# A change to a kernel

A Trainium2 kernel in raw Bass for eight cores. Each change is traced through the code before it is run; then its result is given, and at the end why.

## The inputs

The reference program's inputs, by name, type and shape, before any split over the cores:

~~~text
L0_attn_x: float32 [8, 2048, 1024]
L0_attn_W_in: float32 [1024, 3072]
L0_attn_b_in: float32 [3072]
L0_attn_k0: float32 [1, 1024, 128]
L0_attn_k1: float32 [1, 1024, 128]
L0_attn_gamma: float32 [1024]
L0_attn_beta: float32 [1024]
L0_attn_W_out: float32 [1024, 1024]
L0_attn_b_out: float32 [1024]
L0_ffn_enc_W: float32 [1024, 2048]
L0_ffn_enc_b: float32 [2048]
L0_ffn_s2c_W: float32 [2048, 64]
L0_ffn_s2c_b: float32 [64]
L0_ffn_rW1: float32 [64, 64]
L0_ffn_rb1: float32 [64]
L0_ffn_rW2: float32 [64, 8]
L0_ffn_rb2: float32 [8]
L0_ffn_We1: float32 [8, 64, 1024]
L0_ffn_be1: float32 [8, 1024]
L0_ffn_We2: float32 [8, 1024, 64]
L0_ffn_be2: float32 [8, 64]
L0_ffn_c2s_W: float32 [64, 2048]
L0_ffn_c2s_b: float32 [2048]
L0_ffn_dec_W: float32 [2048, 1024]
L0_ffn_dec_b: float32 [1024]
L0_ffn_ln_g: float32 [1024]
L0_ffn_ln_b: float32 [1024]
~~~

## The kernel

This version passes the check below. Parts that the changes do not touch are left out, as marked.

~~~python
import math
import numpy as np
import concourse.bass as bass
import concourse.mybir as mybir
from concourse.bass_utils import run_bass_kernel_spmd
F32 = mybir.dt.float32
BF16 = mybir.dt.bfloat16
Alu = mybir.AluOpType
Act = mybir.ActivationFunctionType
AX = mybir.AxisListType.X
D = 1024
CH = 128
TQ = 512
NTQ = TQ // CH
class Ticks:
    def __init__(self, nc, known):
        self.nc, self.known = nc, known
        self.sems, self.count, self.value = {}, {}, {}
    def sem(self, name):
        if name not in self.sems:
            self.sems[name] = self.nc.alloc_semaphore(name)
        return self.sems[name]
    def _up(self, by, name, key):
        self.count[name] = self.count.get(name, 0) + by
        assert (name, key) not in self.value, (name, key)
        self.value[name, key] = self.count[name]
        return self.sem(name), by
    def up(self, name, *key):
        return self._up(1, name, key)
    def dma(self, name, *key):
        return self._up(16, name, key)
    def at(self, name, *key):
        if self.known is None:
            return self.sem(name), 1
        return self.sem(name), self.known[name, key]
    def all(self, name):
        return self.sem(name), 1 if self.known is None else self.known[name, "all"]
    def table(self):
        out = dict(self.value)
        for name, n in self.count.items():
            out[name, "all"] = n
        return out
def make_consts():
# ... lines 44 to 46 left out
    F = np.stack([np.cos(ang), np.sin(ang)])
    G = np.stack([np.cos(ang).T, np.sin(ang).T]) / 128.0
# ... lines 49 to 55 left out
SHAPES = [
# ... lines 57 to 70 left out
WEIGHTS = [n for n, _ in SHAPES]
BANK_OF = {1: 0, 6: 0, 7: 0, 4: 0, 2: 1, 5: 2, 3: 2}
OPENS = (1, 2, 5)
T_OF = {4: 3, 5: 0, 6: 1, 7: 2}
B_OF = {1: (0, 0), 2: (1, 0), 3: (1, 1)}
READ_BEFORE = {6: "a", 7: "b", 4: "c", 3: "C22"}
LATE = (2, 3, 0, 1)
NR = 7
K1 = 1024
EPS = 1e-5
def in_turn(n):
    out = [(0, 1)]
    for g in range(n):
        out += [(g, 2), (g, 6), (g, 5), (g, 7)]
        if g + 1 < n:
            out.append((g + 1, 1))
        out += [(g, 4), (g, 3)]
    return out
def side_by_side():
    return [(g, p) for p in (1, 2, 6, 5, 7, 4, 3) for g in range(2)]
def plain_slots():
    return [(i, s, j, th) for i in range(3) for s in range(2) for j in range(2) for th in range(2)]
PROJ = ("v", "x1", "x2")
SPIKES, SPIKE_SLOT = [], []
# ... lines 95 to 98 left out
QUADS = {}
# ... lines 100 to 128 left out
def _build(T, known):
    NQ = T // TQ
    nc = bass.Bass("TRN2", target_bir_lowering=False)
    ticks = Ticks(nc, known)
    up, dma, at, every = ticks.up, ticks.dma, ticks.at, ticks.all
    dx = nc.dram_tensor("x", [T, D], F32, kind="ExternalInput").ap()
    dy = nc.dram_tensor("y", [T, D], F32, kind="ExternalOutput").ap()
    dw = {n: nc.dram_tensor(n, s, F32, kind="ExternalInput").ap() for n, s in SHAPES}
    dcF = nc.dram_tensor("cF", [2, 128, 128], F32, kind="ExternalInput").ap()
    dcG = nc.dram_tensor("cG", [2, 128, 128], F32, kind="ExternalInput").ap()
    dcI = nc.dram_tensor("cI", [128, 128], F32, kind="ExternalInput").ap()
    dcJ = nc.dram_tensor("cJ", [128, 128], F32, kind="ExternalInput").ap()
    tw = nc.dram_tensor("tw", [4 * len(QUADS), 128, K1], F32, kind="Internal").ap()
    zcar = nc.dram_tensor("zcar", [4, 128, 2, 512], F32, kind="Internal").ap()
    gdram = nc.dram_tensor("gdram", [2, 8, 512], F32, kind="Internal").ap()
    def sb(name, p, cols):
        return nc.alloc_sbuf_tensor(name, [p, cols], F32).ap()
# ... lines 146 to 174 left out
    pb = [nc.alloc_psum_tensor("pb%d" % i, [128, 512], F32).ap() for i in range(8)]
    F_R, F_I, G_R, G_I, IDENT, JOIN = (s_cons[:, i * 128:(i + 1) * 128] for i in range(6))
    CHUNKS = chunk_order(NQ)
    SLOT = {key: n for n, key in enumerate(CHUNKS)}
    A_OF = {1: 0, 2: 1, 3: 6, 4: 3, 5: 4, 6: 5, 7: 2}
    A5_OF = {1: 0, 2: 1, 3: 1, 4: 3, 5: 4, 6: 0, 7: 2}
    def operand(kind, pr):
        if kind in PROJ:
            return s_m[:, A_OF[pr] * 1024:][:, 0:1024]
        if kind == "enc":
            return s_r2[:, A_OF[pr] * 1024:][:, 0:1024]
        if kind == "out":
            return s_r2[:, A5_OF[pr] * 1024:][:, 0:1024]
        return s_m[:, A5_OF[pr] * 2048:][:, 0:2048]
    def blk(buf, n, size=1024):
        return buf[:, n * size:(n + 1) * size]
    def v_of(h):
        return s_m[:, 7168:9216] if h == 0 else s_u[:, 0:2048]
    def x1_of(h):
        return s_m[:, 9216:11264] if h == 0 else s_u[:, 2048:4096]
    s_small = s_m[:, 10240:11264]
    def utile(t):
        return s_u[:, t * D:(t + 1) * D]
    def xs(n):
        return s_cv[:, n * 1024:(n + 1) * 1024]
    s_lng, s_lnb, s_decb = xs(2), xs(3), xs(4)
    def cvset(u, m):
        return s_cv[:, (u % 3) * 2048 + m * 512:][:, 0:512]
    def part(bank):
        return bank[:, :].rearrange("p (t c) -> p t c", c=256)
    def tmp(bset, n):
        return s_abc[:, bset * 1536 + n * 512:][:, 0:512]
    def dst(kind, g, th, s):
        if kind == "x2":
            return blk(s_r2, 2 * th + g)[:, s * 512:(s + 1) * 512].rearrange("p (t c) -> p t c", c=256)
        if kind in ("v", "x1"):
            buf = (v_of if kind == "v" else x1_of)(g).rearrange("p (t d) -> p t d", d=512)
            return buf[:, 2 * th:2 * th + 2, s * 256:(s + 1) * 256]
        buf = s_u.rearrange("p (t d) -> p t d", d=D)
        return buf[:, 2 * th:2 * th + 2, g * 512 + s * 256:][:, :, 0:256]
    def bias(kind, g, th, s):
        if kind == "x2":
            return s_b2[:, 4 * g + 2 * s:4 * g + 2 * s + 2].unsqueeze(2).broadcast_to([128, 2, 256])
        if kind in ("v", "x1"):
            col = (0 if kind == "v" else 512) + s * 256
            return s_bias[:, col:col + 256].unsqueeze(1).broadcast_to([128, 2, 256])
        if kind == "out":
            return dst(kind, g, th, s)
        return s_decb[:, g * 512 + s * 256:][:, 0:256].unsqueeze(1).broadcast_to([128, 2, 256])
    def weights(kind):
        if kind in PROJ:
            return dw["L0_attn_W_in"][:, PROJ.index(kind) * D:(PROJ.index(kind) + 1) * D], 1024
        if kind == "out":
            return dw["L0_attn_W_out"], 1024
        if kind == "enc":
            return dw["L0_ffn_enc_W"], 1024
        return dw["L0_ffn_dec_W"], 2048
    def quarter(kind, g, i, j, sub):
        w, k = weights(kind)
        r = i * (k // 2) + sub * 512
        c = g * 512 + j * 256
        return w[r:r + 512, c:c + 256].rearrange("(kc p) m -> p kc m", p=128)
    def as_chunk(ap):
        return ap.rearrange("p (kc m) -> p kc m", m=256)
    def stat(name, t):
        o = (("ln12", "ln3", "ln4", "ln5", "ln6").index(name) * 4 + t) * 24
        return lambda lo, hi: s_st[:, o + lo:o + hi]
    def ksp(cj, part_, h):
        return s_ksp[:, cj * 2048 + part_ * 1024 + h * 512:][:, 0:512]
    lg3 = s_gt[:, 0:32].rearrange("p (t e) -> p t e", e=8)
    pr3 = s_gt[:, 32:64].rearrange("p (t e) -> p t e", e=8)
    mk3 = s_gt[:, 64:96].rearrange("p (t e) -> p t e", e=8)
    M1, M2, S12, REC = (s_gt[:, 96 + 4 * i:100 + 4 * i] for i in range(4))
    MHALF, ZERO = s_half[:, 0:2], s_half[:, 2:3]
    def home(n):
        if n >= 6 and n % 2:
            return [blk(s_m, i) for i in range(4)]
        return [blk(s_hb, i) for i in range(3)] + [s_g]
    def staging(m):
        return s_m[:, 4096 + m * 1024:][:, 0:1024] if m < 3 else blk(s_r2, 6)
    def after_slot(n):
        out = []
        for j in range(NTQ):
            for name, at_ in (("st5", 6 * j + 4), ("ap5", 6 * j + 5), ("st6", 6 * j + 7), ("ap6", 6 * j + 8),
                              ("out", 6 * j + 9)):
                if at_ == n:
                    out.append((name, LATE[j]))
            for name, at_ in (("st12", 6 * j + 1), ("ap12", 6 * j + 2), ("turn0", 6 * j + 3), ("turn1", 6 * j + 4)):
                if at_ == n:
                    out.append((name, j))
        return out
    def per_e(a):
        return a.unsqueeze(2).broadcast_to([128, 4, 8])
    def sync_program(sp):
        def load(key):
            n = SLOT[key]
            kind, s, g, pr, sub = key
            if n >= NR:
                old = CHUNKS[n - NR]
                if old[0] in ("we1", "we2"):
                    sp.wait_ge(*at(old[0], old[1], 8 * old[2] + 7))
                elif old[0] == "dec":
                    sp.wait_ge(*at("mm", *old[:4], old[4]))
                elif old[0] in PROJ and old[1] == 0:
                    sp.wait_ge(*at("mm", old[0], 0, old[2], old[3], 1))
                    sp.wait_ge(*at("tw", old[0], old[2]))
                else:
                    sp.wait_ge(*at("mm", *old[:4], 0))
            buf, sem = s_ring[n % NR], dma("ring%d" % (n % NR), *key)
            if kind == "we1":
                sp.dma_start(buf[:, :], dw["L0_ffn_We1"][2 * g:2 * g + 2].rearrange("e k h -> (e k) h")).then_inc(*sem)
            elif kind == "we2":
                sp.dma_start(buf.rearrange("p (e hc m) -> p e hc m", e=2, m=64),
                             dw["L0_ffn_We2"][2 * g:2 * g + 2].rearrange("e (hc p) m -> p e hc m", p=128)
                             ).then_inc(*sem)
            elif kind in PROJ and s == 0:
                sp.dma_start(as_chunk(buf), quarter(kind, g, pr[0], pr[1], 0)).then_inc(*sem)
            elif pr in B_OF:
                sp.dma_start(as_chunk(buf), quarter(kind, g, *B_OF[pr], sub)).then_inc(*sem)
            else:
                if s == (1 if kind in PROJ else 0):
                    sp.wait_ge(*every("tw_out%d" % QUADS[kind, g, sub]))
                sp.dma_start(buf[:, :], tw[4 * QUADS[kind, g, sub] + T_OF[pr]]).then_inc(*sem)
        def rows(q, t):
            return dx[q * TQ + t * 128:q * TQ + (t + 1) * 128, :]
        def carry_in(a, h, cj):
            sp.wait_ge(*at("spill%d%d" % (h, cj), a - 1))
            if cj == 0:
                if h == 0 and a >= 2:
                    sp.wait_ge(*at("ev", "dec", a - 2, 1, "C12"))
                if h == 1:
                    sp.wait_ge(*at("inv", a, 0, 5))
                    sp.wait_ge(*at("w", a, 0, 6))
                to = s_cv[:, 4096:6144].rearrange("p (m c) -> p m c", c=512)[:, 0:3:2, :]
            else:
                to = s_abc[:, 1536:2560].rearrange("p (m c) -> p m c", c=512)
            sp.dma_start(to, zcar[2 * h + cj]).then_inc(*dma("carry%d%d" % (h, cj), a))
        def bias_in(a, h):
            if a or h:
                sp.wait_ge(*(at("ev", "x1", a, 0, "C12" if a else "C22") if h else at("bout", a - 1, 3)))
            for i in range(2):
                col = i * D + h * 512
                sp.dma_start(s_bias[:, i * 512:(i + 1) * 512],
                             dw["L0_attn_b_in"][col:col + 512].unsqueeze(0).broadcast_to([128, 512])
                             ).then_inc(*dma("bias%d" % i, a, h))
        def gates_in(f, pair):
            if pair == 0:
                sp.wait_ge(*at("gdram", f))
            if pair >= 2:
                sp.wait_ge(*at("o_ev", f, pair - 2))
            elif f:
                sp.wait_ge(*at("o_ev", f - 1, pair + 2))
            else:
                sp.wait_ge(*every("tw_out%d" % QUADS["dec", 0, 0]))
                sp.wait_ge(*every("tw_out%d" % QUADS["dec", 1, 0]))
            for e in range(2):
                row = gdram[f % 2, 2 * pair + e:2 * pair + e + 1, :].broadcast_to([64, 512])
                sp.dma_start(s_g[64 * e:64 * e + 64, (pair % 2) * 512:(pair % 2 + 1) * 512], row
                             ).then_inc(*dma("gates%d" % (pair % 2), f, pair, e))
        for t in range(NTQ):
            sp.dma_start(utile(t), rows(0, t)).then_inc(*dma("x%d" % t, 0))
        for p in range(-1, NQ):
# ... lines 337 to 347 left out
            for h in range(2):
# ... lines 349 to 354 left out
                                    load((PROJ[i], 0, h, (j, s), 0))
                    else:
                        for i, (g, pr) in enumerate(in_turn(3)):
                            if i == 12:
                                carry_in(a, h, 0)
                            if i == 14 and h == 0:
                                gates_in(f, 0)
                                gates_in(f, 1)
                            if i == 8 and h == 1:
                                gates_in(f, 2)
                                gates_in(f, 3)
                            load((PROJ[g], a, h, pr, 0))
                if f >= 0:
                    if a == NQ and h == 0:
                        gates_in(f, 0)
                        gates_in(f, 1)
                    for i in range(2):
                        load(("we1", f, 2 * h + i, 0, 0))
                        load(("we2", f, 2 * h + i, 0, 0))
                    if 1 <= a < NQ:
                        sp.wait_ge(*at("ev", "x2", a, h, "C12"))
                        carry_in(a, h, 1)
                if a == NQ and h == 0:
                    gates_in(f, 2)
                    gates_in(f, 3)
            if f >= 0:
                if a < NQ:
                    sp.wait_ge(*at("gate", a, 0, 3))
                    sp.wait_ge(*at("fwd", a, 0, 7))
                sp.wait_ge(*at("s2c", f))
                sp.dma_start(s_small[0:64, :], dw["L0_ffn_c2s_W"][:, 0:1024]
                             ).then_inc(*dma("c2sw", f, 0))
                sp.dma_start(s_small[64:128, :], dw["L0_ffn_c2s_W"][:, 1024:2048]
                             ).then_inc(*dma("c2sw", f, 1))
            if a < NQ:
                for i, (g, pr) in enumerate(side_by_side()):
                    if i == 3:
                        sp.wait_ge(*at("ev", "x1", a, 1, "C12" if a else "C22"))
                        sp.dma_start(s_bias[:, :], dw["L0_attn_b_out"].unsqueeze(0).broadcast_to([128, 1024])
                                     ).then_inc(*dma("bo", a))
# ... lines 395 to 402 left out
            if f >= 0:
                for i, (g, pr) in enumerate(side_by_side()):
# ... lines 405 to 412 left out
                    if i == 9 and a < NQ:
                        sp.wait_ge(*at("tp_xf", a, 1, 7))
                        for n, (to, name) in enumerate(((s_lng, "L0_ffn_ln_g"), (s_lnb, "L0_ffn_ln_b"))):
                            sp.dma_start(to, dw[name].unsqueeze(0).broadcast_to([128, 1024])).then_inc(*dma("lngb", f, n))
                    for sub in range(2):
                        load(("dec", f, g, pr, sub))
                        if a < NQ and i == 9 and sub == 1:
                            sp.wait_ge(*at("c2s", f, 15))
                            sp.dma_start(s_small.rearrange("p (kc m) -> p kc m", m=64),
                                         dw["L0_ffn_s2c_W"].rearrange("(kc p) m -> p kc m", p=128)
# ... lines 423 to 435 left out
    def tensor_program(pe):
# ... lines 437 to 502 left out
        def turn_xf(a, n):
            t = LATE[n]
            for half in range(2):
                if half == 0:
                    pe.wait_ge(*at("app", "ln4", a, t))
                if n:
                    pe.wait_ge(*at("xf_at", a, LATE[n - 1], half))
                for k in range(4):
                    kc = 4 * half + k
                    pe.transpose(pb[6 + half][:, k * 128:(k + 1) * 128], xs(n)[:, kc * 128:(kc + 1) * 128], IDENT
                                 ).then_inc(*up("tp_xf", a, t, kc))
# ... lines 514 to 526 left out
        def join(f):
            pe.wait_ge(*at("part", f))
            pe.matmul(pb[7][:, :], JOIN, s_tmp[:, :], start=True, stop=True).then_inc(*up("join", f))
        def hidden(f):
            pe.wait_ge(*at("cont", f))
            pe.matmul(pb[6][0:64, :], s_rw1[:, :], s_cont[0:64, :], start=True, stop=True).then_inc(*up("rw1", f))
        def logits(f):
            pe.wait_ge(*at("tanh", f))
            for t in range(NTQ):
                mm = pe.matmul(pb[7][:, t * 8:(t + 1) * 8], s_of[0:64, t * 128:(t + 1) * 128], s_rw2[:, :],
                               start=True, stop=True, skip_group_check=True)
            mm.then_inc(*up("rw2", f))
        def turn_gates(f):
            pe.wait_ge(*at("chosen", f))
            for t in range(NTQ):
                mm = pe.transpose(pb[6][0:8, t * 128:(t + 1) * 128], s_gt[:, t * 8:(t + 1) * 8], IDENT)
            mm.then_inc(*up("gates_tp", f))
# ... lines 544 to 573 left out
        def first_layer(f, n):
            pair, hc = n // 8, n % 8
            c = SLOT["we1", f, pair, 0, 0]
            if hc == 0:
                pe.wait_ge(*at("ring%d" % (c % NR), *CHUNKS[c]))
            if n >= 2:
                pe.wait_ge(*at("relu", f, n - 2))
            for e in range(2):
                mm = pe.matmul(pb[2 * (n % 2) + e][:, :], s_ring[c % NR][64 * e:64 * e + 64, hc * 128:(hc + 1) * 128],
                               s_cont[64 * e:64 * e + 64, :], start=True, stop=True, tile_position=(64 * e, 0))
            mm.then_inc(*up("we1", f, n))
        def second_layer(f, n):
            pair, hc = n // 8, n % 8
            c = SLOT["we2", f, pair, 0, 0]
            if hc == 0:
                pe.wait_ge(*at("ring%d" % (c % NR), *CHUNKS[c]))
                if pair:
                    pe.wait_ge(*at("o_ev", f, pair - 1))
            pe.wait_ge(*at("relu", f, n))
            for e in range(2):
                mm = pe.matmul(pb[6][64 * e:64 * e + 64, :], s_ring[c % NR][:, (e * 8 + hc) * 64:(e * 8 + hc + 1) * 64],
                               blk(s_hb, (n % 3) * 2 + e, 512), start=(hc == 0), stop=(hc == 7),
                               tile_position=(0, 64 * e))
            mm.then_inc(*up("we2", f, n))
        def join_of(f):
            pe.wait_ge(*at("of", f, 3))
            pe.matmul(pb[6][:, :], JOIN, s_of[:, :], start=True, stop=True).then_inc(*up("join_of", f))
        def c2s(f, n):
            if n == 0:
                pe.wait_ge(*at("of2", f))
                pe.wait_ge(*at("c2sw", f, 1))
                if f + 1 < NQ:
                    pe.wait_ge(*at("gate", f + 1, 1, 7))
            else:
                pe.wait_ge(*at("c2s", f, 2 * n - 1))
            for e in range(2):
                mm = pe.matmul(pb[6 + e][:, :], s_small[64 * e:64 * e + 64, n * 128:(n + 1) * 128],
                               s_tmp[64 * e:64 * e + 64, :], start=True, stop=True, tile_position=(64 * e, 0))
            mm.then_inc(*up("c2s_mm", f, n))
        pe.wait_ge(*every("setup"))
        for cj in range(2):
            for c in range(8):
                mm = pe.transpose(pb[2 * cj + c // 4][:, (c % 4) * 128:(c % 4 + 1) * 128],
                                  s_cv[:, cj * 1024 + c * 128:cj * 1024 + (c + 1) * 128], IDENT)
                if c % 4 == 3:
                    mm.then_inc(*up("taps_tp", cj, c // 4))
        for cj in range(2):
            for half in range(2):
                pe.wait_ge(*at("taps_ev", cj, half))
# ... lines 623 to 630 left out
        for p in range(-1, NQ):
            f, a = p, p + 1
            if f >= 0:
                ready = 0
                for n, (g, pr) in enumerate(in_turn(4)):
                    waits = ()
                    if pr == 1:
# ... lines 638 to 640 left out
                        if g < 2:
                            waits = (at("ev", *before, "C21"), at("ev", *before, "C11"), at("ev", *before, "C12"))
                        else:
                            waits = (at("sig", f, g - 2, 1, 0), at("ev", *before, "C11"), at("ev", *before, "C12"))
                    elif g == 0:
                        waits = (at("xfS", f, {6: "S2", 5: "S1", 7: "S3", 3: "S4"}.get(pr, "S1")),)
# ... lines 647 to 784 left out
    def vector_program(dv):
        def evict(kind, s, g, step):
            bset = PROJ.index(kind) % 2 if kind in PROJ else g % 2
            sub = 1 if kind == "dec" else 0
            X, Y, Z = (part(pb[3 * bset + i]) for i in range(3))
# ... lines 790 to 797 left out
                dv.tensor_tensor(kept, X, bias(kind, g, th, c), Alu.add).then_inc(*up("ev", kind, s, g, step))
            elif step == "C21":
                dv.tensor_tensor(to, X, bias(kind, g, th, c), Alu.add).then_inc(*up("ev", kind, s, g, step))
            elif step == "C11":
                dv.tensor_tensor(to, kept, Y, Alu.add).then_inc(*up("ev", kind, s, g, step))
            else:
                dv.tensor_tensor(to, kept, Z, Alu.add).then_inc(*up("ev", kind, s, g, step))
        def evict_enc(f, g, step):
            bset = g % 2
            kept = tmp(bset, {"C11": 0, "C12": 1, "C22": 2}[step])
            bank = pb[3 * bset + (1 if step == "C11" else 2)]
            dv.wait_ge(*at("aev", "enc", f, g, {"C11": "a", "C12": "b", "C22": "c"}[step]))
            dv.wait_ge(*at("mm", "enc", f, g, {"C11": 2, "C12": 3, "C22": 7}[step], 0))
            dv.tensor_tensor(kept, kept, bank[:, :], Alu.add).then_inc(*up("ev", "enc", f, g, step))
        def evict_plain(i, h, s, th):
            kind = PROJ[i]
            dv.wait_ge(*at("mm", kind, 0, h, (1, s), th))
            dv.tensor_tensor(dst(kind, h, th, s), part(pb[2 * s + th]), bias(kind, h, th, s), Alu.add
                             ).then_inc(*up("ev", kind, 0, h, ("C11", "C12", "C21", "C22")[2 * th + s]))
        def stats(name, s, t, src):
            st = stat(name, t)
            dv.bn_stats(st(0, 6), src[:, 0:512])
            dv.bn_stats(st(6, 12), src[:, 512:1024])
            dv.drain()
            dv.bn_aggr(st(12, 14), st(0, 12))
            dv.drain()
            if name == "ln12":
                dv.tensor_scalar(st(15, 16), st(13, 14), 1.0 + EPS, EPS * EPS, Alu.mult, Alu.add)
            dv.tensor_scalar(st(14, 15), st(13, 14), EPS, None, Alu.add)
            dv.tensor_scalar(st(20, 21), st(12, 13), -1.0, None, Alu.mult).then_inc(*up("st_" + name, s, t))
# ... lines 828 to 867 left out
        def gate(a, h, u):
            cj, i = u // 4, u % 4
            dv.wait_ge(*at("inv", a, h, u))
            dv.drain()
            if cj == 0:
                x1 = x1_of(h)[:, i * 512:(i + 1) * 512]
                dv.tensor_tensor(x1, pb[7][:, :], x1, Alu.mult).then_inc(*up("gate", a, h, u))
            else:
                x2 = blk(s_r2, 2 * (i // 2) + h).rearrange("p (c q) -> p c q", q=256)
                x2 = x2[:, :, (i % 2) * 128:(i % 2 + 1) * 128]
                dv.tensor_tensor(x2, pb[7].rearrange("p (c t) -> p c t", t=128), x2, Alu.mult
                                 ).then_inc(*up("gate", a, h, u))
        def weigh(f, pair):
            dv.wait_ge(*at("we2", f, 8 * pair + 7))
            dv.wait_ge(*at("gates%d" % (pair % 2), f, pair, 1))
            gates = s_g[:, (pair % 2) * 512:(pair % 2 + 1) * 512]
            to = s_of if pair == 0 else s_tmp
            dv.drain()
            dv.scalar_tensor_tensor(to[:, :], pb[6][:, :], s_be2[:, pair:pair + 1], gates, Alu.add, Alu.mult
                                    ).then_inc(*up("o_ev", f, pair))
            if pair:
                dv.drain()
                dv.tensor_tensor(s_of[:, :], s_of[:, :], s_tmp[:, :], Alu.add).then_inc(*up("of", f, pair))
        def route(f):
            dv.wait_ge(*at("rw2", f))
            dv.tensor_tensor(lg3, pb[7][:, 0:32].rearrange("p (t e) -> p t e", e=8),
                             s_rb2.unsqueeze(1).broadcast_to([128, 4, 8]), Alu.add)
            dv.drain()
            dv.tensor_reduce(M1, lg3, AX, Alu.max)
            dv.drain()
            dv.tensor_tensor(lg3, lg3, per_e(M1), Alu.subtract).then_inc(*up("shifted", f))
        def choose(f):
# ... lines 900 to 913 left out
            dv.drain()
            dv.tensor_tensor(lg3, pr3, per_e(REC), Alu.mult).then_inc(*up("chosen", f))
        def sums(buf, size, name, key, which, blocks):
            for m in which:
                to, left, right, op = blocks[m]
                dv.drain()
                dv.tensor_tensor(blk(buf, to, size), blk(buf, left, size), blk(buf, right, size), op
                                 ).then_inc(*up(name, key, m))
        SEVEN = {"S1": (4, 2, 3, Alu.add), "S2": (5, 4, 0, Alu.subtract), "S3": (2, 0, 2, Alu.subtract),
                 "S4": (6, 1, 5, Alu.subtract)}
        FIVE = {"S1": (4, 2, 3, Alu.add), "S3": (2, 0, 2, Alu.subtract), "S2": (0, 4, 0, Alu.subtract),
                "S4": (1, 1, 0, Alu.subtract)}
        STEPS = {1: ("a",), 2: ("C11",), 6: ("b",), 5: (), 7: ("c", "C22"), 4: ("C21",), 3: ("C12",)}
        def residual(a, t):
            n = LATE.index(t)
            dv.wait_ge(*at("app", "ln3", a, t))
            dv.wait_ge(*at("xr%d" % n, a))
            dv.tensor_tensor(utile(t), utile(t), xs(n), Alu.add).then_inc(*up("res1", a, t))
            dv.drain()
            stats("ln4", a, t, utile(t))
        for t in range(NTQ):
            dv.wait_ge(*at("x%d" % t, 0))
            stats("ln12", 0, t, utile(t))
        for cj in range(2):
            for half in range(2):
                dv.wait_ge(*at("taps_tp", cj, half))
                dv.tensor_copy(s_cv[:, 2048 + cj * 1024 + half * 512:][:, 0:512], pb[2 * cj + half][:, :]
                               ).then_inc(*up("taps_ev", cj, half))
        for cj in range(2):
            for half in range(2):
                dv.wait_ge(*at("kfwd", cj, half))
                for part_ in range(2):
                    dv.tensor_copy(ksp(cj, part_, half), pb[4 + part_][:, :]).then_inc(*up("kev", cj, half, part_))
        for p in range(-1, NQ):
            f, a = p, p + 1
            if f >= 0:
                for n, (g, pr) in enumerate(in_turn(4)):
# ... lines 951 to 953 left out
                    for what, t in after_slot(n):
                        if f >= 1 and what == "st5":
                            dv.wait_ge(*at("sigd", f - 1, t))
                            stats("ln5", f - 1, t, utile(t))
                        if f >= 1 and what == "st6":
                            dv.wait_ge(*at("aff", f - 1, t))
                            stats("ln6", f - 1, t, utile(t))
                        if a < NQ and what == "st12":
# ... lines 962 to 971 left out
            for h in range(2):
                if a < NQ:
                    for i in range(2):
                        dv.wait_ge(*at("bias%d" % i, a, h))
                if a == 0:
                    if h == 1:
# ... lines 978 to 1052 left out
                            stats("ln3", a, t, utile(t))
                dv.drain()
                for t in (0, 1):
                    stats("ln3", a, t, utile(t))
                for t in (2, 3):
                    residual(a, t)
            if f >= 0:
                dv.wait_ge(*at("decb", f if a < NQ else f - 1))
                for n, (g, pr) in enumerate(side_by_side()):
                    if n == 2:
                        for t in (0, 1):
                            if a < NQ:
                                dv.wait_ge(*at("x1out%d" % t, a))
                                dv.wait_ge(*at("app", "ln4", a, t))
                            else:
                                dv.wait_ge(*at("yout%d" % t, f - 1))
                    if n == 8:
                        for t in (2, 3):
                            if a < NQ:
                                dv.wait_ge(*at("x1out%d" % t, a))
                                dv.wait_ge(*at("app", "ln4", a, t))
                            else:
                                dv.wait_ge(*at("yout%d" % t, f - 1))
# ... lines 1076 to 1080 left out
                    if n == 6 and a < NQ:
                        dv.wait_ge(*at("xf_at", a, LATE[3], 1))
                        if a == 0:
                            for i in range(3):
                                for h in range(2):
                                    dv.wait_ge(*every("tw_out%d" % QUADS[PROJ[i], h, 0]))
                    if 6 <= n <= 9 and a < NQ:
                        sums(s_r2, 1024, "xfS", a, (("S1", "S2", "S3", "S4")[n - 6],), SEVEN)
                    if a == NQ and n == 11:
                        for t in (2, 3):
                            dv.wait_ge(*at("sigd", f, t))
                            stats("ln5", f, t, utile(t))
            else:
                for t in (0, 1):
                    residual(0, t)
                dv.wait_ge(*at("xf_at", 0, LATE[3], 1))
                for i in range(3):
                    for h in range(2):
                        dv.wait_ge(*every("tw_out%d" % QUADS[PROJ[i], h, 0]))
                sums(s_r2, 1024, "xfS", 0, ("S1", "S2", "S3", "S4"), SEVEN)
        f = NQ - 1
        for t in (2, 3):
            dv.wait_ge(*at("aff", f, t))
            stats("ln6", f, t, utile(t))
        for t in (0, 1):
            dv.wait_ge(*at("sigd", f, t))
            stats("ln5", f, t, utile(t))
        for t in (0, 1):
            dv.wait_ge(*at("aff", f, t))
            stats("ln6", f, t, utile(t))
    def scalar_program(ac):
        def normed(name, s, t, to, src, n=0):
            st = stat(name, t)
            ac.wait_ge(*at("rs_" + name, s, t))
            return ac.activation(to, src, Act.Identity, bias=st(18 + n, 19 + n), scale=st(16 + n, 17 + n))
        def xn_turned(a, t, half):
            for k in range(4):
                kc = 4 * half + k
                bank = pb[6 + half] if a == 0 else pb[7]
                to = blk(s_m, 2 * (t // 2) + half)[:, k * 256 + (t % 2) * 128:][:, 0:128]
                ac.wait_ge(*at("tp_xn", a, t, 4 * half + 3))
                ac.activation(to, bank[:, k * 128:(k + 1) * 128], Act.Identity, bias=s_bA[:, kc:kc + 1],
                              scale=s_gA[:, kc:kc + 1]).then_inc(*up("xn_at", a, t, kc))
        def xf_turned(a, n):
            t = LATE[n]
            for half in range(2):
                to = blk(s_r2, 2 * (t // 2) + half).rearrange("p (c q) -> p c q", q=256)
                to = to[:, :, (t % 2) * 128:(t % 2 + 1) * 128]
                ac.wait_ge(*at("tp_xf", a, t, 4 * half + 3))
                ac.copy(to, pb[6 + half].rearrange("p (c t) -> p c t", t=128)).then_inc(*up("xf_at", a, t, half))
        def kept_enc(f, g, step):
            n = {"a": 0, "b": 1, "c": 2}[step]
            ac.wait_ge(*at("mm", "enc", f, g, {"a": 1, "b": 6, "c": 7}[step], 0))
            ac.copy(tmp(g % 2, n), pb[3 * (g % 2)][:, :]).then_inc(*up("aev", "enc", f, g, step))
        def spikes(f, g, th, s):
# ... lines 1136 to 1140 left out
            else:
                ac.wait_ge(*at("ev", "enc", f, g, {(0, 0): "C11", (1, 1): "C22", (0, 1): "C12"}[th, s]))
                src = tmp(g % 2, {(0, 0): 0, (1, 1): 2, (0, 1): 1}[th, s])
            if n >= 6:
# ... lines 1145 to 1149 left out
            act.then_inc(*up("sig", f, g, th, s))
        def relu(f, n):
            pair, hc = n // 8, n % 8
            ac.wait_ge(*at("we1", f, n))
            if n >= 3:
                ac.wait_ge(*at("we2", f, n - 3))
            for e in range(2):
                m = (2 * pair + e) * 8 + hc
                act = ac.activation(blk(s_hb, (n % 3) * 2 + e, 512), pb[2 * (n % 2) + e][:, :], Act.Relu,
                                    bias=s_be1[:, m:m + 1])
            act.then_inc(*up("relu", f, n))
        def spikes_c2s(f, n):
            ac.wait_ge(*at("c2s_mm", f, n))
            to = s_m[:, 0:8192].rearrange("p (th kh q) -> p th kh q", th=2, kh=2)
            for e in range(2):
                ac.activation(to[:, :, e, n * 256:(n + 1) * 256], part(pb[6 + e]), Act.Sigmoid,
                              bias=s_c2sb[:, 8 * e + n:8 * e + n + 1]).then_inc(*up("c2s", f, 2 * n + e))
        def rows(q, t):
            return dy[q * TQ + t * 128:q * TQ + (t + 1) * 128, :]
        def store_x1(a, t):
            ac.wait_ge(*at("res1", a, t))
            ac.dma_start(rows(a, t), utile(t)).then_inc(*dma("x1out%d" % t, a))
        def z_of(a, t):
            ac.wait_ge(*at("z%d" % t, a))
            normed("ln12", a, t, utile(t), utile(t)).then_inc(*up("app", "z", a, t))
        def sigmoid_dec(f, t):
            ac.wait_ge(*at("ev", "dec", f, 1, "C21" if t >= 2 else "C12"))
            ac.activation(utile(t), utile(t), Act.Sigmoid, bias=ZERO).then_inc(*up("sigd", f, t))
        def route(f):
            ac.wait_ge(*at("rw1", f))
            ac.activation(s_of[0:64, :], pb[6][0:64, :], Act.Tanh, bias=s_rb1[:, 0:1]).then_inc(*up("tanh", f))
            ac.wait_ge(*at("shifted", f))
            ac.activation(s_gt[:, 32:64], s_gt[:, 0:32], Act.Exp, bias=ZERO).then_inc(*up("exp", f))
        def content(f):
            ac.wait_ge(*at("s2c", f))
            ac.copy(s_tmp[:, :], pb[6][:, :]).then_inc(*up("part", f))
            ac.wait_ge(*at("join", f))
            ac.activation(s_cont[:, :], pb[7][:, :], Act.Identity, bias=s_s2cb[:, 0:1]).then_inc(*up("cont", f))
        def gates_out(f):
            ac.wait_ge(*at("gates_ev", f))
            ac.dma_start(gdram[f % 2], s_tmp[0:8, :]).then_inc(*dma("gdram", f))
        def load(dst_, src, sem):
            ac.dma_start(dst_, src).then_inc(*dma(sem, dst_.tensor.name, dst_.offset))
        load(s_cons[:, 0:256].rearrange("p (s b) -> p s b", b=128), dcF.rearrange("s p b -> p s b"), "setup")
# ... lines 1194 to 1200 left out
        for t in range(NTQ):
            normed("ln12", 0, t, utile(t), utile(t), 1).then_inc(*up("app", "xn", 0, t))
        ac.wait_ge(*every("setup2"))
        for t in range(NTQ):
            for half in range(2):
                xn_turned(0, t, half)
        for p in range(-1, NQ):
            f, a = p, p + 1
            if f >= 0:
                for n, (g, pr) in enumerate(in_turn(4)):
                    if f == 0 and n == 0:
                        for m in range(2):
                            ac.wait_ge(*every("tw_out%d" % QUADS["dec", m, 0]))
                            ac.wait_ge(*every("tw_out%d" % QUADS["dec", m, 1]))
                    if pr == 1:
                        kept_enc(f, g, "a")
# ... lines 1217 to 1227 left out
                    for what, t in after_slot(n):
                        if f >= 1 and what == "st5":
                            sigmoid_dec(f - 1, t)
                        if f >= 1 and what == "ap5":
                            normed("ln5", f - 1, t, utile(t), utile(t)).then_inc(*up("app", "ln5", f - 1, t))
                        if f >= 1 and what == "ap6":
                            normed("ln6", f - 1, t, utile(t), utile(t)).then_inc(*up("app", "ln6", f - 1, t))
                        if a < NQ and what == "ap12":
                            normed("ln12", a, t, xs(t % 2), xs(t % 2), 1).then_inc(*up("app", "xn", a, t))
                        if a < NQ and what in ("turn0", "turn1"):
                            xn_turned(a, t, int(what[4]))
# ... lines 1239 to 1260 left out
                ac.copy(s_tmp[:, :], pb[6][:, :]).then_inc(*up("of2", f))
                for n in range(8):
                    spikes_c2s(f, n)
            if a < NQ:
                for t in LATE:
                    normed("ln3", a, t, utile(t), utile(t)).then_inc(*up("app", "ln3", a, t))
                for t in LATE:
                    store_x1(a, t)
                    normed("ln4", a, t, xs(LATE.index(t)), utile(t)).then_inc(*up("app", "ln4", a, t))
                for n in range(4):
                    xf_turned(a, n)
        f = NQ - 1
        for t in (2, 3):
            sigmoid_dec(f, t)
        for t in (2, 3):
            normed("ln5", f, t, utile(t), utile(t)).then_inc(*up("app", "ln5", f, t))
        for t in (2, 3):
            normed("ln6", f, t, utile(t), utile(t)).then_inc(*up("app", "ln6", f, t))
        for t in (0, 1):
            sigmoid_dec(f, t)
        for t in (0, 1):
            normed("ln5", f, t, utile(t), utile(t)).then_inc(*up("app", "ln5", f, t))
        for t in (0, 1):
            normed("ln6", f, t, utile(t), utile(t)).then_inc(*up("app", "ln6", f, t))
    def gpsimd_program(gp):
        ORDER = [("out", g, 0) for g in range(2)] + [("enc", g, 0) for g in range(4)]
        ORDER += [("dec", g, j) for g in range(2) for j in range(2)]
        def sum_load(n):
            kind, g, sub = ORDER[n]
            if n == 7:
                gp.wait_ge(*at("mm", "x2", 0, 1, (1, 1), 1))
            for m, (i, j) in enumerate(((0, 0), (0, 1), (1, 0), (1, 1))):
                gp.dma_start(as_chunk(home(n)[m]), quarter(kind, g, i, j, sub)).then_inc(*dma("tw_in%d" % (n >= 6 and n % 2), n, m))
        def sum_part(n, m):
# ... lines 1295 to 1306 left out
        def sum_store(n):
            b11, b12, b21, b22 = home(n)
            quad = QUADS[ORDER[n]]
            gp.drain()
            for m, src in enumerate((b11, b22, b12, b21)):
                gp.dma_start(tw[4 * quad + m], src).then_inc(*dma("tw_out%d" % quad, m))
        def reuse(n):
            gp.wait_ge(*every("tw_out%d" % QUADS[ORDER[n]]))
        def power(name, s, t):
            st = stat(name, t)
            k = 2 if name == "ln12" else 1
            gp.wait_ge(*at("st_" + name, s, t))
            gp.tensor_tensor(st(16, 16 + k), st(14, 14 + k), MHALF[:, 0:k], Alu.pow)
            gp.drain()
            gp.tensor_tensor(st(18, 18 + k), st(16, 16 + k), st(20, 21).broadcast_to([128, k]), Alu.mult
                             ).then_inc(*up("rs_" + name, s, t))
        def combine(a, h, u):
# ... lines 1324 to 1327 left out
            if a == 0 and i == 0:
                gp.tensor_tensor(m2, m2, m3, Alu.add).then_inc(*up("w", a, h, u))
                return
            gp.tensor_tensor(m2, m2, m3, Alu.add)
# ... lines 1332 to 1345 left out
        def add_bout(a, t):
            gp.wait_ge(*at("app", "z", a, t))
            gp.wait_ge(*at("bo", a))
            gp.tensor_tensor(utile(t), utile(t), s_bias[:, :], Alu.add).then_inc(*up("bout", a, t))
        def affine(f, t):
            fl = f if f + 1 < NQ else f - 1
            gp.wait_ge(*at("app", "ln5", f, t))
            gp.wait_ge(*at("lngb", fl, 1))
            gp.tensor_tensor(utile(t), utile(t), s_lng, Alu.mult)
            gp.drain()
            gp.tensor_tensor(utile(t), utile(t), s_lnb, Alu.add).then_inc(*up("aff", f, t))
        def store_y(f, t):
            gp.wait_ge(*at("app", "ln6", f, t))
            gp.wait_ge(*at("x1out%d" % t, f))
            gp.dma_start(dy[f * TQ + t * 128:f * TQ + (t + 1) * 128, :], utile(t), accum_op=Alu.add
                         ).then_inc(*dma("yout%d" % t, f))
        def sum_dec(f, m):
            to, left, right, op = {"S1": (4, 2, 3, Alu.add), "S3": (2, 0, 2, Alu.subtract),
                                   "S2": (0, 4, 0, Alu.subtract), "S4": (1, 1, 0, Alu.subtract)}[m]
            gp.drain()
            for half in range(2):
                to_, left_, right_ = (blk(s_m, x, 2048)[:, half * 1024:(half + 1) * 1024] for x in (to, left, right))
                sum_ = gp.tensor_tensor(to_, left_, right_, op)
            sum_.then_inc(*up("dS", f, m))
        def load(dst_, src):
            gp.dma_start(dst_, src, allow_slow_non_contiguous=True).then_inc(*dma("setup2", dst_.tensor.name, dst_.offset))
# ... lines 1372 to 1416 left out
        for p in range(-1, NQ):
# ... lines 1418 to 1455 left out
            if f >= 0:
                gp.wait_ge(*at("c2s", f, 15))
                sum_dec(f, "S1")
            if a < NQ:
                for t in LATE:
                    power("ln4", a, t)
            if f >= 0:
                sum_dec(f, "S3")
                gp.wait_ge(*at("mm", "dec", f, 1, 1, 1))
                sum_dec(f, "S2")
                gp.wait_ge(*at("mm", "dec", f, 1, 2, 1))
                sum_dec(f, "S4")
        f = NQ - 1
        for ts in ((2, 3), (0, 1)):
            for t in ts:
                power("ln5", f, t)
            for t in ts:
                affine(f, t)
            for t in ts:
                power("ln6", f, t)
            for t in ts:
                store_y(f, t)
    with nc.Block() as block:
        block.tensor(tensor_program)
        block.vector(vector_program)
        block.scalar(scalar_program)
        block.gpsimd(gpsimd_program)
        block.sync(sync_program)
    return nc, ticks.table()
def build_nc(T):
    _, table = _build(T, None)
    return _build(T, table)[0]
_CACHE = {}
def kernel(**inputs):
    x = np.ascontiguousarray(np.asarray(inputs["L0_attn_x"], dtype=np.float32))
    B, T, D_ = x.shape
# ... lines 1492 to 1502 left out
~~~

## The check

Each version is built for the chip and then run in the instruction-level simulator with its race detector on. The run must end, and the outputs must be finite and agree with the reference within bounds. A version can fail by a data race, a semaphore race, a deadlock, NaN or inf, wrong values, a read of memory that it has not written, or a refusal by the build. The simulator fills memory that was never written with NaN and refuses most reads of bytes that still belong to an earlier tile.

## Change 1, to the kernel above

~~~diff
--- before.py
+++ after.py
@@ -252,6 +252,8 @@
         return [blk(s_hb, i) for i in range(3)] + [s_g]
     def staging(m):
         return s_m[:, 4096 + m * 1024:][:, 0:1024] if m < 3 else blk(s_r2, 6)
+    def c2s_bank(f, n, e):
+        return 3 * (n % 2) + e if f + 1 == NQ else 6 + e
     def after_slot(n):
         out = []
         for j in range(NTQ):
@@ -364,19 +366,22 @@
                                 gates_in(f, 2)
                                 gates_in(f, 3)
                             load((PROJ[g], a, h, pr, 0))
-                if f >= 0:
-                    if a == NQ and h == 0:
-                        gates_in(f, 0)
-                        gates_in(f, 1)
+                if 0 <= f < NQ - 1:
                     for i in range(2):
                         load(("we1", f, 2 * h + i, 0, 0))
                         load(("we2", f, 2 * h + i, 0, 0))
-                    if 1 <= a < NQ:
+                    if a >= 1:
                         sp.wait_ge(*at("ev", "x2", a, h, "C12"))
                         carry_in(a, h, 1)
-                if a == NQ and h == 0:
-                    gates_in(f, 2)
-                    gates_in(f, 3)
+            if f == NQ - 1:
+                for pair in range(4):
+                    load(("we1", f, pair, 0, 0))
+                    if pair == 3:
+                        gates_in(f, 0)
+                        gates_in(f, 1)
+                        gates_in(f, 2)
+                    load(("we2", f, pair, 0, 0))
+                gates_in(f, 3)
             if f >= 0:
                 if a < NQ:
                     sp.wait_ge(*at("gate", a, 0, 3))
@@ -604,10 +609,12 @@
                 pe.wait_ge(*at("c2sw", f, 1))
                 if f + 1 < NQ:
                     pe.wait_ge(*at("gate", f + 1, 1, 7))
+            elif f + 1 < NQ:
+                pe.wait_ge(*at("c2s", f, 2 * n - 1))
             else:
-                pe.wait_ge(*at("c2s", f, 2 * n - 1))
+                pe.wait_ge(*(at("c2s", f, 2 * n - 3) if n >= 2 else at("relu", f, 31)))
             for e in range(2):
-                mm = pe.matmul(pb[6 + e][:, :], s_small[64 * e:64 * e + 64, n * 128:(n + 1) * 128],
+                mm = pe.matmul(pb[c2s_bank(f, n, e)][:, :], s_small[64 * e:64 * e + 64, n * 128:(n + 1) * 128],
                                s_tmp[64 * e:64 * e + 64, :], start=True, stop=True, tile_position=(64 * e, 0))
             mm.then_inc(*up("c2s_mm", f, n))
         pe.wait_ge(*every("setup"))
@@ -931,6 +938,28 @@
             dv.tensor_tensor(utile(t), utile(t), xs(n), Alu.add).then_inc(*up("res1", a, t))
             dv.drain()
             stats("ln4", a, t, utile(t))
+        def last_part_stats(q):
+            f = NQ - 1
+            for t in (0, 1):
+                u, st = utile(t), stat("ln5", t)
+                for k in {0: (0,), 1: (1, 2), 3: (3,)}[q]:
+                    dv.wait_ge(*at("sigq", f, t, (0, 1, 1, 2)[k]))
+                    dv.bn_stats(stat("ln3", t)(6 * k, 6 * k + 6), u[:, 256 * k:256 * k + 256])
+                if q == 3:
+                    dv.drain()
+                    dv.bn_aggr(st(12, 14), stat("ln3", t)(0, 24))
+                    dv.drain()
+                    dv.tensor_scalar(st(14, 15), st(13, 14), EPS, None, Alu.add)
+                    dv.tensor_scalar(st(20, 21), st(12, 13), -1.0, None, Alu.mult).then_inc(*up("st_ln5", f, t))
+        def last_affine(t):
+            f, st, u = NQ - 1, stat("ln5", t), utile(t)
+            dv.wait_ge(*at("rs_ln5", f, t))
+            dv.wait_ge(*at("lngb", f - 1, 1))
+            dv.scalar_tensor_tensor(u, u, st(20, 21), s_lng, Alu.add, Alu.mult)
+            dv.drain()
+            dv.scalar_tensor_tensor(u, u, st(16, 17), s_lnb, Alu.mult, Alu.add)
+            dv.drain()
+            stats("ln6", f, t, u)
         for t in range(NTQ):
             dv.wait_ge(*at("x%d" % t, 0))
             stats("ln12", 0, t, utile(t))
@@ -1090,6 +1119,11 @@
                         for t in (2, 3):
                             dv.wait_ge(*at("sigd", f, t))
                             stats("ln5", f, t, utile(t))
+                        last_part_stats(0)
+                    if a == NQ and n == 12:
+                        for t in (2, 3):
+                            last_affine(t)
+                        last_part_stats(1)
             else:
                 for t in (0, 1):
                     residual(0, t)
@@ -1098,16 +1132,9 @@
                     for h in range(2):
                         dv.wait_ge(*every("tw_out%d" % QUADS[PROJ[i], h, 0]))
                 sums(s_r2, 1024, "xfS", 0, ("S1", "S2", "S3", "S4"), SEVEN)
-        f = NQ - 1
-        for t in (2, 3):
-            dv.wait_ge(*at("aff", f, t))
-            stats("ln6", f, t, utile(t))
+        last_part_stats(3)
         for t in (0, 1):
-            dv.wait_ge(*at("sigd", f, t))
-            stats("ln5", f, t, utile(t))
-        for t in (0, 1):
-            dv.wait_ge(*at("aff", f, t))
-            stats("ln6", f, t, utile(t))
+            last_affine(t)
     def scalar_program(ac):
         def normed(name, s, t, to, src, n=0):
             st = stat(name, t)
@@ -1162,7 +1189,7 @@
             ac.wait_ge(*at("c2s_mm", f, n))
             to = s_m[:, 0:8192].rearrange("p (th kh q) -> p th kh q", th=2, kh=2)
             for e in range(2):
-                ac.activation(to[:, :, e, n * 256:(n + 1) * 256], part(pb[6 + e]), Act.Sigmoid,
+                ac.activation(to[:, :, e, n * 256:(n + 1) * 256], part(pb[c2s_bank(f, n, e)]), Act.Sigmoid,
                               bias=s_c2sb[:, 8 * e + n:8 * e + n + 1]).then_inc(*up("c2s", f, 2 * n + e))
         def rows(q, t):
             return dy[q * TQ + t * 128:q * TQ + (t + 1) * 128, :]
@@ -1270,16 +1297,20 @@
                 for n in range(4):
                     xf_turned(a, n)
         f = NQ - 1
+        def sigmoid_part(t, q, lo, hi, *done):
+            ac.wait_ge(*at("ev", "dec", f, *done))
+            u = utile(t)[:, lo:hi]
+            ac.activation(u, u, Act.Sigmoid, bias=ZERO).then_inc(*up("sigq", f, t, q))
         for t in (2, 3):
             sigmoid_dec(f, t)
-        for t in (2, 3):
-            normed("ln5", f, t, utile(t), utile(t)).then_inc(*up("app", "ln5", f, t))
+        for t in (0, 1):
+            sigmoid_part(t, 0, 0, 256, 0, "C11")
+        for t in (0, 1):
+            sigmoid_part(t, 1, 256, 768, 0, "C12")
         for t in (2, 3):
             normed("ln6", f, t, utile(t), utile(t)).then_inc(*up("app", "ln6", f, t))
         for t in (0, 1):
-            sigmoid_dec(f, t)
-        for t in (0, 1):
-            normed("ln5", f, t, utile(t), utile(t)).then_inc(*up("app", "ln5", f, t))
+            sigmoid_part(t, 2, 768, 1024, 1, "C12")
         for t in (0, 1):
             normed("ln6", f, t, utile(t), utile(t)).then_inc(*up("app", "ln6", f, t))
     def gpsimd_program(gp):
@@ -1470,8 +1501,6 @@
             for t in ts:
                 power("ln5", f, t)
             for t in ts:
-                affine(f, t)
-            for t in ts:
                 power("ln6", f, t)
             for t in ts:
                 store_y(f, t)
~~~

### Trace

1. Hunks in order.
   - `c2s_bank`: for the last f, banks 0,1 (n even) or 3,4 (n odd). Otherwise 6,7.
   - sync: the last pass loads we1/we2 for pairs 0..3 in one loop, with gates 0..2 between we1 pair 3 and we2 pair 3, and gates 3 at the end.
   - `c2s` on PE: new wait and new bank.
   - vector: new `last_part_stats` (semaphores sigq and st_ln5, scratch `stat("ln3")`) and `last_affine`.
   - vector, last pass: calls at n=11 and n=12, and a new tail.
   - `spikes_c2s`: new bank.
   - scalar tail: `sigmoid_part` added; ln5 `normed` removed.
   - gpsimd tail: `affine` removed.

2. Sync order. The old last pass loaded we1 0, we2 0, we1 1, we2 1, then pairs 2 and 3. The new loop gives the same ring sequence, so `SLOT` (its `chunk_order` is left out) sees no reordering. For f < NQ-1, a = f+1 >= 1 always holds, so `if a >= 1` equals the old condition. The removed lines for a == NQ are exactly those now in the new block.

3. Can the late gates hang? we1 pair 3 stands six loads after we1 pair 0, so its ring predecessor lies before the we loads and needs nothing from the gates. `gates_in(f,0)` waits gdram f and o_ev(f-1,2); `gates_in(f,1)` waits o_ev(f-1,3). Both come from earlier work. `gates_in(f,2)` waits o_ev(f,0), which needs we2 n=7 (pair 0 weights loaded) and gates0 for pair 0, issued just before. The following we2 pair 3 has we1 pair 0 as ring predecessor and waits we1 n=7. `gates_in(f,3)` waits o_ev(f,1), needing only pair 1 weights and gates1. No wait points forward. Each gates semaphore is raised again only after the o_ev that followed its previous wait.

4. c2s banks on the last pass.
   - n=0 writes 0,1 and n=1 writes 3,4, both after relu 31.
   - First-layer n=30 used banks 0,1 and n=31 used banks 2,3. Scalar relu runs in order, so relu 31 covers both.
   - n=2 waits c2s 1, the e=1 read of n=0, so banks 0,1 are free. n=7 waits c2s 11, the last read of n=5 in banks 3,4.
   - Bank 4 was last read by the enc C11 eviction, before its sig, before s2c, content and the experts.
   - The two row tiles of one n lie in different banks. Bank 3 had row tile 64 at n=31, which relu 31 shows finished. The Trainium skill's PSUM page warns of different row tiles in one bank, and this spacing meets that.

5. Do dec products enter banks 0..5 while scalar still reads them? PE's own last wait in c2s is now c2s 11, where earlier it was 13. dec (0,1) takes bank 0, read by n=6 as c2s 12; dec (1,1) takes bank 3, read by n=7 as c2s 14; product 2 of g=1 takes bank 4, read as c2s 15. Operand 1 is `s_m` block 0 (th 0, kh 0), filled by e=0 of all n, so the whole block is ready at c2s 14. Block 1 is ready at c2s 15. A wait for whole blocks orders every bank. A wait per `sub` (sub 0 needs only n=0..3, c2s 6) would leave bank 0 exposed. The dec waits are in left-out lines, so nothing printed shows such a split. This stays the open risk.

6. Evictions and column split for t=0,1. `dst` puts C11 of g at g*512..+256 and C12 at g*512+256..+512. Part 0 covers 0:256 after C11 of g=0. Part 1 covers 256:768: C12 of g=0 (n=12) and C11 of g=1 (n=3, earlier on the same vector queue). Part 2 covers 768:1024 after C12 of g=1 (n=13). Together 256+512+256 = 1024, each column passed through sigmoid once. Vector waits for sigq part 0 at n=11 and part 1 at n=12 before the next eviction into those tiles.

7. Vector statistics. q=0 runs k=0, q=1 runs k=1,2, q=3 runs k=3; the sigq index (0,1,1,2) matches. Four groups of six values fill `stat("ln3")` 0..24, each over 256 columns, so equal counts aggregate correctly. Are the old ln3 cells still read? `residual(a, t)` waited app ln3 for every t, after gpsimd's rs_ln3, so those reads and writes are past. Drains stand before `bn_aggr` and before the two `tensor_scalar` that read it. st(14,15) and st(20,21) are what `power` reads with k=1.

8. `last_affine`. First op: (u + (-mean))*g; second: *rstd + b. The old form was (u*rstd - mean*rstd)*g + b, the same value. rs_ln5 comes from gpsimd after st_ln5, so st(16) and st(20) are complete, a vector read-after-write included. s_lng and s_lnb have lngb f-1, the same load the old affine chose for the last f. The Trainium skill's VectorE page says a read-after-write on one engine is unsafe without a wait; here drain instructions separate the two ops and precede ln6 stats. All SBUF inputs start at partition 0, so its quadrant warning does not apply.

9. Tail cycle check.
   - Vector n=11: sigd 2,3, ln5 stats, part 0. Scalar reaches part 0 right after sigd 3.
   - Vector n=12: C12 of g=0 is evicted first (the old n=11 block already needed C21 of its own n, so evictions precede these blocks). Then `last_affine(2)` waits rs_ln5, from gpsimd after st_ln5. Part 1 waits only that C12.
   - Scalar next does ln6 for 2,3, after gpsimd power ln6, after vector stats ln6. Then part 2 waits n=13.
   - gpsimd stores y for 2,3, then powers ln5 for 0,1 after part 3 stats.
   
   Every edge points backward.

10. Removed increments. app ln5 and aff of the last f have no printed waiter left: `store_y` waits app ln6 and x1out, and `after_slot` work uses f-1 <= NQ-2. sigd for t=0,1 of the last f likewise has none. sigq is raised only by scalar, in order, so no wait can be met by another engine's increment.

11. Weighing. No printed line gives a failure. The riskiest new access is dec writing banks 0, 3 and 4 after c2s; the full-block operand dependency on c2s 14 and 15 closes it, if the unseen dec waits are for whole blocks. The statistics reuse closes on app ln3. The forecast is a pass, with a data race on those banks as the main alternative.

Verdict before the run: it passes the check (chance of passing: 73 in 100).

### Result

The version passed the check. It also gave the right result on a Trainium2 chip.

## Why change 1 passed

A near version deadlocked:

~~~text
DeadlockException: Deadlock detected!
simulate(): machine quiescent with 5 timeline(s) still parked — deadlock:
  Core 0: DVE waits for ACT, ACT waits for DVE.
  Core 0: DVE is stuck at I-9335 (EventSemaphore, just before kernel.py:947): sigq (Sem195) is 4 and must be >= 5. ACT I-10985 (Activation, kernel.py:1303) would add 1, but comes 1 instruction after I-10984, where ACT is stuck; 1 more instruction would add to it.
  Core 0: ACT is stuck at I-10984 (EventSemaphore, just before kernel.py:1303): ev (Sem113) is 309 and must be >= 310. DVE I-9343 (TensorTensor, kernel.py:811) would add 1, but comes 8 instructions after I-9335, where DVE is stuck.
[cut]
~~~

From that version to this one:

~~~diff
--- before.py
+++ after.py
@@ -944,5 +944,5 @@
                 u, st = utile(t), stat("ln5", t)
                 for k in {0: (0,), 1: (1, 2), 3: (3,)}[q]:
-                    dv.wait_ge(*at("sigq", f, t, 2 if k == 3 else k))
+                    dv.wait_ge(*at("sigq", f, t, (0, 1, 1, 2)[k]))
                     dv.bn_stats(stat("ln3", t)(6 * k, 6 * k + 6), u[:, 256 * k:256 * k + 256])
                 if q == 3:
~~~

The rule comes from the code: a quarter's statistics may wait only for a sigmoid part that ACT can finish without a later DVE instruction. `sigmoid_part` cuts the 1024 columns into 0:256, 256:768 and 768:1024, while `bn_stats` takes four groups of 256. Groups k=1 and k=2 (256:512, 512:768) both lie in part 1, hence `(0, 1, 1, 2)[k]`.

The near version's `2 if k == 3 else k` gives 2 for k=2. ACT raises `sigq` in the order part 0 (t=0, 1), part 1, part 2, so the counts are 1, 2, then 3, 4, then 5, 6. `last_part_stats(1)` runs in the n=12 block; at t=0, k=1 needs 3 and passes, and k=2 would need 5. Part 2 waits for `"C12"` of g=1, which DVE evicts only at n=13.

The message matches: DVE is stuck with `sigq` at 4, needing 5. ACT is stuck with `ev` at 309, needing 310, and that increment is DVE's TensorTensor I-9343, 8 instructions after I-9335. With index 1 the waits are 3 and 4, which ACT meets after `"C12"` of g=0, already evicted at n=12.

The other risk, `dec` products entering banks 0, 1, 3 and 4 as the last `spikes_c2s` read them, raised no report in the passing run; the guarding waits are left out.

The trace in hindsight. The forecast was right. Steps 6, 7 and 9 decided it: the parts cover the columns once, "the sigq index (0,1,1,2) matches", and part 1 needs only g=0's `"C12"`. Those close the near version's deadlock.

Step 3 is false in "needing only pair 1 weights and gates1": `second_layer` at pair 1 also waits `at("o_ev", f, pair - 1)`, that is o_ev(f,0), so pair 0 and gates0 are needed too. Both are issued earlier, so no cycle follows.

Step 5 rested on left-out `dec` waits and left the banks open; the passing run reported no race there. Step 2's ring order rested on the left-out `chunk_order`, and step 9's place of the evictions was inferred; the near version's message agrees with the latter.

To carry over. When a tail is cut into unequal parts shared by two engines, map each consumer group's columns to the part that covers them, and check that this part's producer does not wait for a later instruction of the consumer's own queue.
